# Bounding the indirect gather DMAs in flight, with the gather semaphores indexed by flight slot instead of by ring slot

A Trainium2 kernel in raw Bass, reviewed for correctness before it was run.

## The reference

~~~python
import numpy as np
import jax
import jax.numpy as jnp
def _softmax(x, axis=-1):
    return jax.nn.softmax(x, axis=axis)
def _gelu(x):
    return jax.nn.gelu(x, approximate=True)
def _silu(x):
    return jax.nn.silu(x)
def _sigmoid(x):
    return jax.nn.sigmoid(x)
def _layernorm(x, axis=-1, eps=1e-05):
    m = jnp.mean(x, axis=axis, keepdims=True)
    v = jnp.var(x, axis=axis, keepdims=True)
    return (x - m) / jnp.sqrt(v + eps)
def _scatter_add(tgt, idx, src, axis=0):
    return tgt.at[idx].add(src)
def _segment_sum(src, seg, n):
    return jax.ops.segment_sum(src, seg, n)
kernel_name = 'mk_dlrm_tower_d1_rec_r8_5889e6'
def setup_inputs(seed: int=0):
    np.random.seed(seed)
    _w = jnp.asarray
    def _rec_inputs():
        import jax
        import jax.numpy as jnp
        _tk = jax.random.key(seed)
        dense_ctx = jax.random.normal(jax.random.fold_in(_tk, 190), (512, 16), jnp.float32)
        ids = jnp.stack([jax.random.randint(jax.random.fold_in(_tk, 200 + f), (512,), 0, v, jnp.int32) for f, v in enumerate([1250, 1250, 12500, 1250, 12500, 1250, 12500, 1250, 1000, 12500, 125000, 1250, 1250, 12500, 12500, 125000, 1250, 1000, 1250, 125000, 1250, 1000, 1250, 12500, 1250, 1250, 1250, 1250, 1250, 1250, 1250, 1250])], axis=1)
        tbl_0 = 0.05 * jax.random.normal(jax.random.fold_in(_tk, 500 + 0), (1250, 64), jnp.float32)
        tbl_1 = 0.05 * jax.random.normal(jax.random.fold_in(_tk, 500 + 1), (1250, 64), jnp.float32)
        tbl_2 = 0.05 * jax.random.normal(jax.random.fold_in(_tk, 500 + 2), (12500, 64), jnp.float32)
        tbl_3 = 0.05 * jax.random.normal(jax.random.fold_in(_tk, 500 + 3), (1250, 64), jnp.float32)
        tbl_4 = 0.05 * jax.random.normal(jax.random.fold_in(_tk, 500 + 4), (12500, 64), jnp.float32)
        tbl_5 = 0.05 * jax.random.normal(jax.random.fold_in(_tk, 500 + 5), (1250, 64), jnp.float32)
        tbl_6 = 0.05 * jax.random.normal(jax.random.fold_in(_tk, 500 + 6), (12500, 64), jnp.float32)
        tbl_7 = 0.05 * jax.random.normal(jax.random.fold_in(_tk, 500 + 7), (1250, 64), jnp.float32)
        tbl_8 = 0.05 * jax.random.normal(jax.random.fold_in(_tk, 500 + 8), (1000, 64), jnp.float32)
        tbl_9 = 0.05 * jax.random.normal(jax.random.fold_in(_tk, 500 + 9), (12500, 64), jnp.float32)
        tbl_10 = 0.05 * jax.random.normal(jax.random.fold_in(_tk, 500 + 10), (125000, 64), jnp.float32)
        tbl_11 = 0.05 * jax.random.normal(jax.random.fold_in(_tk, 500 + 11), (1250, 64), jnp.float32)
        tbl_12 = 0.05 * jax.random.normal(jax.random.fold_in(_tk, 500 + 12), (1250, 64), jnp.float32)
        tbl_13 = 0.05 * jax.random.normal(jax.random.fold_in(_tk, 500 + 13), (12500, 64), jnp.float32)
        tbl_14 = 0.05 * jax.random.normal(jax.random.fold_in(_tk, 500 + 14), (12500, 64), jnp.float32)
        tbl_15 = 0.05 * jax.random.normal(jax.random.fold_in(_tk, 500 + 15), (125000, 64), jnp.float32)
        tbl_16 = 0.05 * jax.random.normal(jax.random.fold_in(_tk, 500 + 16), (1250, 64), jnp.float32)
        tbl_17 = 0.05 * jax.random.normal(jax.random.fold_in(_tk, 500 + 17), (1000, 64), jnp.float32)
        tbl_18 = 0.05 * jax.random.normal(jax.random.fold_in(_tk, 500 + 18), (1250, 64), jnp.float32)
        tbl_19 = 0.05 * jax.random.normal(jax.random.fold_in(_tk, 500 + 19), (125000, 64), jnp.float32)
        tbl_20 = 0.05 * jax.random.normal(jax.random.fold_in(_tk, 500 + 20), (1250, 64), jnp.float32)
        tbl_21 = 0.05 * jax.random.normal(jax.random.fold_in(_tk, 500 + 21), (1000, 64), jnp.float32)
        tbl_22 = 0.05 * jax.random.normal(jax.random.fold_in(_tk, 500 + 22), (1250, 64), jnp.float32)
        tbl_23 = 0.05 * jax.random.normal(jax.random.fold_in(_tk, 500 + 23), (12500, 64), jnp.float32)
        tbl_24 = 0.05 * jax.random.normal(jax.random.fold_in(_tk, 500 + 24), (1250, 64), jnp.float32)
        tbl_25 = 0.05 * jax.random.normal(jax.random.fold_in(_tk, 500 + 25), (1250, 64), jnp.float32)
        tbl_26 = 0.05 * jax.random.normal(jax.random.fold_in(_tk, 500 + 26), (1250, 64), jnp.float32)
        tbl_27 = 0.05 * jax.random.normal(jax.random.fold_in(_tk, 500 + 27), (1250, 64), jnp.float32)
        tbl_28 = 0.05 * jax.random.normal(jax.random.fold_in(_tk, 500 + 28), (1250, 64), jnp.float32)
        tbl_29 = 0.05 * jax.random.normal(jax.random.fold_in(_tk, 500 + 29), (1250, 64), jnp.float32)
        tbl_30 = 0.05 * jax.random.normal(jax.random.fold_in(_tk, 500 + 30), (1250, 64), jnp.float32)
        tbl_31 = 0.05 * jax.random.normal(jax.random.fold_in(_tk, 500 + 31), (1250, 64), jnp.float32)
        _rk = jax.random.fold_in(_tk, 7)
        W_top1 = 0.0606339 * jax.random.normal(jax.random.fold_in(_tk, 801), (272, 512), jnp.float32)
        W_top2 = 0.0441942 * jax.random.normal(jax.random.fold_in(_tk, 802), (512, 256), jnp.float32)
        W_top3 = 0.0625 * jax.random.normal(jax.random.fold_in(_tk, 803), (256, 1), jnp.float32)
        b_top1 = jnp.zeros((512,), jnp.float32)
        b_top2 = jnp.zeros((256,), jnp.float32)
        return (dense_ctx, ids, tbl_0, tbl_1, tbl_2, tbl_3, tbl_4, tbl_5, tbl_6, tbl_7, tbl_8, tbl_9, tbl_10, tbl_11, tbl_12, tbl_13, tbl_14, tbl_15, tbl_16, tbl_17, tbl_18, tbl_19, tbl_20, tbl_21, tbl_22, tbl_23, tbl_24, tbl_25, tbl_26, tbl_27, tbl_28, tbl_29, tbl_30, tbl_31, W_top1, b_top1, W_top2, b_top2, W_top3)
    dense_ctx, ids, tbl_0, tbl_1, tbl_2, tbl_3, tbl_4, tbl_5, tbl_6, tbl_7, tbl_8, tbl_9, tbl_10, tbl_11, tbl_12, tbl_13, tbl_14, tbl_15, tbl_16, tbl_17, tbl_18, tbl_19, tbl_20, tbl_21, tbl_22, tbl_23, tbl_24, tbl_25, tbl_26, tbl_27, tbl_28, tbl_29, tbl_30, tbl_31, W_top1, b_top1, W_top2, b_top2, W_top3 = _rec_inputs()
    def _L0_rec_setup():
        import jax, jax.numpy as jnp
        import numpy as np
        EMB_DIM = 64
        NUM_FIELDS = 32
        NUM_PAIRS = NUM_FIELDS * (NUM_FIELDS - 1) // 2
        D1 = 256
        BATCH = 256
        key = jax.random.key(seed)
        k1, k2, k3 = jax.random.split(key, 3)
        feat_emb = jax.random.normal(k1, (BATCH, NUM_FIELDS, EMB_DIM), dtype=jnp.float32)
        lim_k = float(np.sqrt(6.0 / (EMB_DIM + EMB_DIM)))
        kernel = jax.random.uniform(k2, (EMB_DIM, NUM_PAIRS, EMB_DIM), minval=-lim_k, maxval=lim_k, dtype=jnp.float32)
        lim_w = float(np.sqrt(6.0 / (NUM_PAIRS + D1)))
        W = jax.random.uniform(k3, (D1, NUM_PAIRS), minval=-lim_w, maxval=lim_w, dtype=jnp.float32)
        b = jnp.zeros((D1,), dtype=jnp.float32)
        return {'feat_emb': feat_emb, 'kernel': kernel, 'W': W, 'b': b}
    _L0_rec_all = _L0_rec_setup()
    _L0_rec_in = {k: v for k, v in _L0_rec_all.items() if k in ('kernel', 'W', 'b')}
    del _L0_rec_all
    return {'dense_ctx': dense_ctx, 'ids': ids, 'tbl_0': tbl_0, 'tbl_1': tbl_1, 'tbl_2': tbl_2, 'tbl_3': tbl_3, 'tbl_4': tbl_4, 'tbl_5': tbl_5, 'tbl_6': tbl_6, 'tbl_7': tbl_7, 'tbl_8': tbl_8, 'tbl_9': tbl_9, 'tbl_10': tbl_10, 'tbl_11': tbl_11, 'tbl_12': tbl_12, 'tbl_13': tbl_13, 'tbl_14': tbl_14, 'tbl_15': tbl_15, 'tbl_16': tbl_16, 'tbl_17': tbl_17, 'tbl_18': tbl_18, 'tbl_19': tbl_19, 'tbl_20': tbl_20, 'tbl_21': tbl_21, 'tbl_22': tbl_22, 'tbl_23': tbl_23, 'tbl_24': tbl_24, 'tbl_25': tbl_25, 'tbl_26': tbl_26, 'tbl_27': tbl_27, 'tbl_28': tbl_28, 'tbl_29': tbl_29, 'tbl_30': tbl_30, 'tbl_31': tbl_31, 'W_top1': W_top1, 'b_top1': b_top1, 'W_top2': W_top2, 'b_top2': b_top2, 'W_top3': W_top3, 'L0_rec_kernel': _L0_rec_in['kernel'], 'L0_rec_W': _L0_rec_in['W'], 'L0_rec_b': _L0_rec_in['b']}
def reference(dense_ctx, ids, tbl_0, tbl_1, tbl_2, tbl_3, tbl_4, tbl_5, tbl_6, tbl_7, tbl_8, tbl_9, tbl_10, tbl_11, tbl_12, tbl_13, tbl_14, tbl_15, tbl_16, tbl_17, tbl_18, tbl_19, tbl_20, tbl_21, tbl_22, tbl_23, tbl_24, tbl_25, tbl_26, tbl_27, tbl_28, tbl_29, tbl_30, tbl_31, W_top1, b_top1, W_top2, b_top2, W_top3, L0_rec_kernel, L0_rec_W, L0_rec_b):
    import jax
    import jax.numpy as jnp
    def _L0_rec_ref(feat_emb, kernel, W, b):
        import jax, jax.numpy as jnp
        import numpy as np
        EMB_DIM = 64
        NUM_FIELDS = 32
        NUM_PAIRS = NUM_FIELDS * (NUM_FIELDS - 1) // 2
        D1 = 256
        BATCH = 256
        num_fields = feat_emb.shape[1]
        rows, cols = np.triu_indices(num_fields, k=1)
        p = feat_emb[:, rows, :]
        q = feat_emb[:, cols, :]
        pij = jnp.einsum('bpe,dpe,bpd->bp', p, kernel, q)
        return pij @ W.T + b
    e = jnp.stack([tbl_0[ids[:, 0]], tbl_1[ids[:, 1]], tbl_2[ids[:, 2]], tbl_3[ids[:, 3]], tbl_4[ids[:, 4]], tbl_5[ids[:, 5]], tbl_6[ids[:, 6]], tbl_7[ids[:, 7]], tbl_8[ids[:, 8]], tbl_9[ids[:, 9]], tbl_10[ids[:, 10]], tbl_11[ids[:, 11]], tbl_12[ids[:, 12]], tbl_13[ids[:, 13]], tbl_14[ids[:, 14]], tbl_15[ids[:, 15]], tbl_16[ids[:, 16]], tbl_17[ids[:, 17]], tbl_18[ids[:, 18]], tbl_19[ids[:, 19]], tbl_20[ids[:, 20]], tbl_21[ids[:, 21]], tbl_22[ids[:, 22]], tbl_23[ids[:, 23]], tbl_24[ids[:, 24]], tbl_25[ids[:, 25]], tbl_26[ids[:, 26]], tbl_27[ids[:, 27]], tbl_28[ids[:, 28]], tbl_29[ids[:, 29]], tbl_30[ids[:, 30]], tbl_31[ids[:, 31]]], axis=1)
    z = _L0_rec_ref(e, L0_rec_kernel, L0_rec_W, L0_rec_b)
    z = z.reshape(z.shape[0], -1)
    h = jnp.concatenate([z, dense_ctx], axis=1)
    h = jnp.maximum(h @ W_top1 + b_top1, 0.0)
    h = jnp.maximum(h @ W_top2 + b_top2, 0.0)
    y = h @ W_top3
    return y
_drawn_inputs = setup_inputs
def setup_inputs(seed=0):
    import zlib
    import numpy as np
    out = dict(_drawn_inputs(seed))
    spreads = {'b_top1': (0.0, 0.1), 'b_top2': (0.0, 0.1), 'L0_rec_b': (0.0, 0.1)}
    factors = {'tbl_0': 3.544,
     'tbl_1': 3.084,
     'tbl_2': 3.098,
     'tbl_3': 3.146,
     'tbl_4': 3.324,
     'tbl_5': 3.166,
     'tbl_6': 3.274,
     'tbl_7': 3.158,
     'tbl_8': 3.543,
     'tbl_9': 3.114,
     'tbl_10': 3.307,
     'tbl_11': 3.13,
     'tbl_12': 3.101,
     'tbl_13': 3.432,
     'tbl_14': 3.234,
     'tbl_15': 3.398,
     'tbl_16': 3.589,
     'tbl_17': 3.242,
     'tbl_18': 3.342,
     'tbl_19': 3.062,
     'tbl_20': 3.251,
     'tbl_21': 3.523,
     'tbl_22': 3.643,
     'tbl_23': 2.97,
     'tbl_24': 3.563,
     'tbl_25': 3.021,
     'tbl_26': 3.108,
     'tbl_27': 3.375,
     'tbl_28': 3.229,
     'tbl_29': 3.384,
     'tbl_30': 3.373,
     'tbl_31': 3.405}
    for name, (base, spread) in spreads.items():
        noise = np.random.default_rng([zlib.crc32(name.encode()), seed]).standard_normal(out[name].shape)
        drawn = base * np.exp(spread * noise) if base else spread * noise
        out[name] = jnp.asarray(drawn.astype(out[name].dtype))
    for name, factor in factors.items():
        out[name] = (out[name] * factor).astype(out[name].dtype)
    return out
~~~

## The kernel before

This version passed the check below.

~~~python
from contextlib import ExitStack
import concourse.bass as bass
from concourse import mybir
F32 = mybir.dt.float32
U32 = mybir.dt.uint32
I32 = mybir.dt.int32
ALU = mybir.AluOpType
ACT = mybir.ActivationFunctionType
P = 128
BATCH = 512
FIELDS = 32
EMB = 64
D1 = 256
CTX = 16
H1, H2 = 512, 256
BT = BATCH // P
CHUNKS = FIELDS // 2
SET = 4
FIRST_FIELDS = [8, 17]
FIELD = FIRST_FIELDS + [f for f in range(FIELDS) if f not in FIRST_FIELDS]
V_ROWS = 125
PER = 8
RUN = 4
IOTA = 10
OH_RING = 8
GROUP = []
for c in range(CHUNKS):
    across = [(c, False, [[(i, 2 * c), (i, 2 * c + 1)] for i in (2 * a, 2 * a + 1)]) for a in range(c)]
    within = [(c, True, [[(2 * a + 1, 2 * a), (2 * a + 2, 2 * a + 3)] for a in (c - 3, c - 1)])] if c % SET == SET - 1 else []
    at = (1 - len(GROUP)) % RUN
    GROUP += across[:at] + within + across[at:]
GROUPS = len(GROUP)
NT = 2 * GROUPS
WITHIN = [g for g in range(GROUPS) if GROUP[g][1]]
FIRST_GROUP = [min(g for g in range(GROUPS) if GROUP[g][0] == c) if c else 0 for c in range(CHUNKS)]
BLOCK, BLOCK_OF = [], []
for g, (_, within, tiles) in enumerate(GROUP):
    BLOCK_OF.append(len(BLOCK))
    if within:
        BLOCK.append(((2 * g + 1, (1, ), tiles[1][1][0]), (2 * g, (0, ), tiles[0][0][0])))
        BLOCK.append(((2 * g, (1, ), tiles[0][1][0]), (2 * g + 1, (0, ), tiles[1][0][0])))
    else:
        BLOCK.append(((2 * g, (0, 1), tiles[0][0][0]), (2 * g + 1, (0, 1), tiles[1][0][0])))
BLOCKS = len(BLOCK)
KS = 8
SLICES = BLOCKS // KS
MATRICES = [BLOCK[s * KS + k][half] for s in range(SLICES) for half in range(2) for k in range(KS)]
NM = len(MATRICES)
FIRST_CHUNK = [min(GROUP[g][0] for g in range(GROUPS) if BLOCK_OF[g] >= s * KS) for s in range(SLICES)]
COLS = 4
SLOTS = 16
WINS = -(-NT // (COLS * SLOTS))
REDUCES = NT // COLS
CTX_ROWS = 96
K_EARLY = 4
DMA_ROWS = 112
T_RING = 3
PROD_RING = RUN + 2
G_RING = 8
LEAD = 3
HALF = BATCH // 2
def pair_index(i, j):
    return i * FIELDS - i * (i + 1) // 2 + (j - i - 1)
def reduced_after(g):
    return range(max(0, (g - RUN - 1) // 2), (g - 1) // 2) if g % RUN == 1 else range(0)
def plan():
    steps, chunks = [], 0
    for g in range(GROUPS):
        while chunks < CHUNKS and (chunks < 2 or g >= FIRST_GROUP[chunks] - min(LEAD, (chunks - 1) // 2)):
            steps.append(("fill", chunks))
            chunks += 1
        steps.append(("group", g))
    return steps
def build(nc, ids, ids_t, iota, pick, tables, kern, w_pairs, b_int, ctx_rows, w_ctx_rows, w1, b1, w2, b2, w3, ident, selector, out):
    steps = plan()
    with ExitStack() as ctx:
        def sb(name, shape, dt=F32):
            return ctx.enter_context(nc.sbuf_tensor(name, shape, dt))
        def sem(name):
            return ctx.enter_context(nc.semaphore(name))
        ids_sb = sb("ids_sb", [P, BT, FIELDS], U32)
        ids_bc = sb("ids_bc", [P, 2, BATCH], I32)
        iota_sb = sb("iota_sb", list(iota.shape))
        table_sb = sb("table_sb", [V_ROWS, 2, PER, EMB])
        one_hot = sb("one_hot", [V_ROWS, OH_RING, BATCH])
        gathered = sb("gathered", [P, G_RING, BT, 2 * EMB])
        x_sb = sb("x_sb", [P, CHUNKS, BATCH])
        own_sb = sb("own_sb", [P, SET // 2, BATCH])
        k_sb = sb("k_sb", [P, BLOCKS, P])
        prod = sb("prod", [P, PROD_RING, 2, BATCH])
        pair_sums = sb("pair_sums", [P, WINS, BATCH])
        ident_sb = sb("ident_sb", [P, P])
        sel_sb = sb("sel_sb", [P, 2 * 32 - 2])
        w_pairs_sb = sb("w_pairs_sb", [P, WINS, D1])
        ctx_sb = sb("ctx_sb", [P, BATCH])
        w_ctx_sb = sb("w_ctx_sb", [P, H1])
        w1_sb = sb("w1_sb", [P, D1 // P, H1])
        w2_sb = sb("w2_sb", [P, H1 // P, H2])
        w3_sb = sb("w3_sb", [P, H2 // P])
        w3_wide = sb("w3_wide", [P, H2 // P, 32])
        b_int_sb = sb("b_int_sb", [P, D1 // P])
        b1_sb = sb("b1_sb", [P, H1 // P])
        b2_sb = sb("b2_sb", [P, H2 // P])
        y_sb = sb("y_sb", [P, P])
        z_sb = own_sb[:, 0:2]
        h1_sb = prod[:, 0:2].rearrange("p a b n -> p (a b) n")
        h2_sb = prod[:, 2]
        t_ps = ctx.enter_context(nc.psum_tensor("t_ps", [P, T_RING, 2, BATCH], F32))
        tp_ps = ctx.enter_context(nc.psum_tensor("tp_ps", [P, BATCH], F32))
        sum_ps = ctx.enter_context(nc.psum_tensor("sum_ps", [P, BATCH], F32))
        z_ps = [tp_ps[:], t_ps[:, (GROUPS - 3) % T_RING, 1, :]]
        y_ps = t_ps[:, (GROUPS - 3) % T_RING, 0, 0:P]
        h1_ps = [t_ps[:, g % T_RING, h, :] for g in (GROUPS - 2, GROUPS - 1) for h in range(2)]
        h2_ps = [[bank[:, 0:HALF] for bank in banks] for banks in ((sum_ps, tp_ps), h1_ps[0:2])]
        ids_in = sem("ids_in")
        iota_in = sem("iota_in")
        picks_in = [sem(f"picks_in{f}") for f in range(2)]
        ident_in = sem("ident_in")
        late_in = sem("late_in")
        w3_cleared = sem("w3_cleared")
        w3_ready = sem("w3_ready")
        k_in = [sem(f"k_in{s}") for s in range(SLICES)]
        rows_in = [sem(f"rows_in{r}") for r in range(G_RING)]
        one_hot_ready = sem("one_hot_ready")
        one_hot_used = sem("one_hot_used")
        filled = sem("filled")
        x_ready = sem("x_ready")
        t_ready = sem("t_ready")
        prod_ready = sem("prod_ready")
        prod_used = sem("prod_used")
        window_kept = sem("window_kept")
        z_done = sem("z_done")
        z_kept_a = sem("z_kept_a")
        z_kept_v = sem("z_kept_v")
        h1_done = sem("h1_done")
        h1_kept_a = sem("h1_kept_a")
        h1_kept_v = sem("h1_kept_v")
        h2_done = sem("h2_done")
        h2_kept_a = sem("h2_kept_a")
        h2_kept_v = sem("h2_kept_v")
        y_done = sem("y_done")
        y_kept = sem("y_kept")
        stored = sem("stored")
        block = ctx.enter_context(nc.Block())
        LATE = [(w_pairs_sb[:], w_pairs), (w1_sb[:], w1[0:D1].rearrange("(k p) n -> p k n", p=P)),
                (w2_sb[:], w2.rearrange("(k p) n -> p k n", p=P)), (ctx_sb[0:CTX_ROWS], ctx_rows),
                (ctx_sb[CTX_ROWS:CTX_ROWS + CTX], ctx_rows[0:CTX]), (w_ctx_sb[0:CTX_ROWS], w_ctx_rows),
                (w_ctx_sb[CTX_ROWS:CTX_ROWS + CTX], w_ctx_rows[0:CTX]),
                (w3_sb[:], w3), (b_int_sb[:], b_int), (b1_sb[:], b1), (b2_sb[:], b2)]
        n_late = 16 * len(LATE)
        @block.sync
        def _(sp):
            sp.dma_start(ids_sb[:], ids.bitcast(U32).rearrange("(t p) f -> p t f", p=P)).then_inc(ids_in, 16)
            for f in range(2):
                field = FIRST_FIELDS[f]
                sp.dma_start(ids_bc[:, f, :], ids_t[field:field + 1, :].broadcast_to([P, BATCH])).then_inc(picks_in[f], 16)
            sp.dma_start(ident_sb[:], ident).then_inc(ident_in, 16)
            sp.dma_start(sel_sb[:], selector).then_inc(ident_in, 16)
            for s in range(SLICES):
                if s == 1:
                    sp.wait_ge(one_hot_ready, 2 * PER)
                if s == K_EARLY:
                    sp.wait_ge(filled, 3)
                    for dst, src in LATE:
                        sp.dma_start(dst, src).then_inc(late_in, 16)
                if s >= K_EARLY:
                    sp.wait_ge(filled, max(1, FIRST_CHUNK[s] - 3))
                for half in range(2):
                    n = (2 * s + half) * KS * P
                    sp.dma_start(k_sb[half * EMB:(half + 1) * EMB, KS * s:KS * (s + 1), :].rearrange("p g m -> p (g m)"),
                                 kern[:, n:n + KS * P]).then_inc(k_in[s], 16)
            sp.wait_ge(y_kept, 1)
            sp.dma_start(out.rearrange("(t n) a -> t (n a)", t=BT), y_sb[::32, :]).then_inc(stored, 16)
            sp.wait_ge(stored, 16)
        @block.gpsimd
        def _(pool):
            pool.memset(w3_wide[:], 0.0).then_inc(w3_cleared, 1)
            pool.wait_ge(ids_in, 16)
            for n in range(CHUNKS - 1):
                if n >= G_RING:
                    pool.wait_ge(filled, n - G_RING + 2)
                for f in range(2):
                    field = FIELD[2 * (n + 1) + f]
                    for t in range(BT):
                        pool.indirect_dma_start(
                            gathered[:, n % G_RING, t, f * EMB:(f + 1) * EMB], None, tables[field],
                            bass.IndirectOffsetOnAxis(ap=ids_sb[:, t, field:field + 1], axis=0),
                        ).then_inc(rows_in[n % G_RING], 16)
        @block.tensor
        def _(pe):
            def pick_rows():
                for r in range(PER):
                    for f in range(2):
                        pe.wait_ge(one_hot_ready, 2 * r + f + 1)
                        mm = pe.matmul(tp_ps[f * EMB:(f + 1) * EMB, :], table_sb[:, f, r, :],
                                       one_hot[:, (2 * r + f) % OH_RING, :], start=(r == 0), stop=(r == PER - 1))
                        mm.then_inc(filled if 2 * r + f == 2 * PER - 1 else one_hot_used, 1)
            def turn(c):
                n = c - 1
                if n == 0:
                    pe.wait_ge(ident_in, 32)
                pe.wait_ge(x_ready, 2 * c)
                pe.wait_ge(rows_in[n % G_RING], 2 * BT * 16 * (n // G_RING + 1))
                for t in range(BT):
                    mm = pe.transpose(tp_ps[:, t * P:(t + 1) * P], gathered[:, n % G_RING, t], ident_sb[:])
                mm.then_inc(filled, 1)
            def products(g):
                c, within, tiles = GROUP[g]
                k = BLOCK_OF[g]
                for s in range(SLICES):
                    if k <= s * KS < k + 1 + within:
                        pe.wait_ge(k_in[s], 32)
                if g >= T_RING:
                    pe.wait_ge(prod_ready, g - T_RING + 1)
                if g == FIRST_GROUP[c]:
                    pe.wait_ge(x_ready, 2 * (c + 1))
                t = t_ps[:, g % T_RING]
                low, high = slice(0, EMB), slice(EMB, P)
                if not within:
                    a = tiles[0][0][0] // 2
                    pe.matmul(t[:, 0, :], k_sb[low, k, :], x_sb[low, a, :], start=True, stop=True)
                    pe.matmul(t[:, 1, :], k_sb[high, k, :], x_sb[high, a, :], start=True, stop=True).then_inc(t_ready, 1)
                    return
                a = c - SET + 1
                pe.matmul(t[low, 0, :], k_sb[high, k, low], x_sb[high, a, :], start=True, stop=True)
                pe.matmul(t[high, 1, :], k_sb[low, k, high], x_sb[low, a + 3, :], start=True, stop=True)
                for q in reduced_after(g):
                    reduce(q)
                pe.matmul(t[low, 1, :], k_sb[high, k + 1, low], x_sb[high, a + 2, :], start=True, stop=True)
                pe.matmul(t[high, 0, :], k_sb[low, k + 1, high], x_sb[low, a + 1, :], start=True,
                          stop=True).then_inc(t_ready, 1)
            def reduce(q):
                w, k = q // SLOTS, q % SLOTS
                pe.wait_ge(prod_ready, 2 * q + 2)
                if k == 0 and w >= 1:
                    pe.wait_ge(window_kept, w)
                for j in range(COLS):
                    t = COLS * q + j
                    mm = pe.matmul(sum_ps[32 * j:32 * j + 32, :], sel_sb[:, 30 - 2 * k:62 - 2 * k],
                                   prod[:, (t // 2) % PROD_RING, t % 2, :], start=(k == 0),
                                   stop=(k == SLOTS - 1 or q == REDUCES - 1), tile_position=(0, 32 * j))
                mm.then_inc(prod_used, 1)
            def z_of(m, wins):
                for w in wins:
                    mm = pe.matmul(z_ps[m], w_pairs_sb[:, w, m * P:(m + 1) * P], pair_sums[:, w, :],
                                   start=(w == 0), stop=(w == WINS - 1))
                return mm
            for kind, n in steps:
                if kind == "fill":
                    if n:
                        turn(n)
                    else:
                        pick_rows()
                else:
                    products(n)
                    for q in reduced_after(n) if n not in WITHIN else ():
                        reduce(q)
            pe.wait_ge(late_in, n_late)
            pe.wait_ge(window_kept, WINS - 1)
            z_of(0, range(WINS - 1))
            pe.wait_ge(prod_ready, GROUPS - 2)
            z_of(1, range(WINS - 1))
            for q in range(REDUCES - RUN // 2, REDUCES):
                reduce(q)
            for n in range(H1 // P):
                rows = slice(32 * n, 32 * n + CTX)
                pe.matmul(h1_ps[n], w_ctx_sb[rows, n * P:(n + 1) * P], ctx_sb[rows, :], start=True, stop=False)
            pe.wait_ge(window_kept, WINS)
            for m in range(2):
                z_of(m, [WINS - 1]).then_inc(z_done, 1)
            for m in range(2):
                pe.wait_ge((z_kept_a, z_kept_v)[m], 1)
                for n in range(H1 // P):
                    mm = pe.matmul(h1_ps[n], w1_sb[:, m, n * P:(n + 1) * P], z_sb[:, m, :], start=False, stop=(m == 1))
                    if m == 1:
                        mm.then_inc(h1_done, 1)
            for half in range(2):
                part = slice(half * HALF, (half + 1) * HALF)
                for m in range(H1 // P):
                    if half == 0:
                        pe.wait_ge((h1_kept_a, h1_kept_v)[m % 2], m // 2 + 1)
                    for n in range(H2 // P):
                        mm = pe.matmul(h2_ps[half][n], w2_sb[:, m, n * P:(n + 1) * P], h1_sb[:, m, part],
                                       start=(m == 0), stop=(m == H1 // P - 1))
                        if m == H1 // P - 1:
                            mm.then_inc(h2_done, 1)
            pe.wait_ge(w3_ready, 1)
            for half in range(2):
                pe.wait_ge(h2_kept_a, half + 1)
                pe.wait_ge(h2_kept_v, half + 1)
                for m in range(H2 // P):
                    for t in (2 * half, 2 * half + 1):
                        mm = pe.matmul(y_ps[32 * t:32 * t + 32, :], w3_wide[:, m, :], h2_sb[:, m, t * P:(t + 1) * P],
                                       start=(m == 0), stop=(m == H2 // P - 1), tile_position=(0, 32 * t))
            mm.then_inc(y_done, 1)
        @block.scalar
        def _(act):
            for rows in (slice(0, DMA_ROWS), slice(DMA_ROWS, V_ROWS)):
                act.dma_start(iota_sb[rows], iota[rows]).then_inc(iota_in, 16)
            for f in range(2):
                table = tables[FIRST_FIELDS[f]].rearrange("(p r) e -> p (r e)", r=PER)
                for rows in (slice(0, DMA_ROWS), slice(DMA_ROWS, V_ROWS)):
                    act.dma_start(table_sb[rows, f].rearrange("p r e -> p (r e)"), table[rows]).then_inc(picks_in[f], 16)
            def keep_window(w):
                act.wait_ge(prod_used, min(SLOTS * (w + 1), REDUCES))
                act.copy(pair_sums[:, w, :], sum_ps[:]).then_inc(window_kept, 1)
            for kind, n in steps:
                if kind == "fill":
                    act.wait_ge(filled, n + 1)
                    act.copy(x_sb[:, n, :], tp_ps[:]).then_inc(x_ready, 1)
                    rows = slice(n % 2 * EMB, (n % 2 + 1) * EMB)
                    if n >= SET and n % SET == 0:
                        act.wait_ge(prod_ready, WITHIN[n // SET - 1] + 1)
                    act.copy(own_sb[rows, n % SET // 2, :], tp_ps[rows, :]).then_inc(x_ready, 1)
                else:
                    for q in reduced_after(n):
                        if q % SLOTS == SLOTS - 1:
                            keep_window(q // SLOTS)
            keep_window(WINS - 1)
            act.wait_ge(late_in, n_late)
            act.wait_ge(w3_cleared, 1)
            act.copy(w3_wide[:, :, 0:1], w3_sb[:].rearrange("p (m a) -> p m a", a=1)).then_inc(w3_ready, 1)
            act.wait_ge(z_done, 1)
            act.activation(z_sb[:, 0, :], z_ps[0], ACT.Identity, bias=b_int_sb[:, 0:1]).then_inc(z_kept_a, 1)
            for m in (0, 2):
                act.wait_ge(h1_done, m + 1)
                act.activation(h1_sb[:, m, :], h1_ps[m], ACT.Relu, bias=b1_sb[:, m:m + 1]).then_inc(h1_kept_a, 1)
            for half in range(2):
                part = slice(half * HALF, (half + 1) * HALF)
                act.wait_ge(h2_done, 2 * half + 1)
                act.activation(h2_sb[:, 0, part], h2_ps[half][0], ACT.Relu, bias=b2_sb[:, 0:1]).then_inc(h2_kept_a, 1)
            act.wait_ge(y_done, 1)
            act.copy(y_sb[:], y_ps).then_inc(y_kept, 1)
        @block.vector
        def _(dve):
            dve.wait_ge(iota_in, 32)
            for n in range(2 * PER):
                r, f = n // 2, n % 2
                if r == 0:
                    dve.wait_ge(picks_in[f], 48)
                if n >= OH_RING:
                    dve.wait_ge(one_hot_used, n - OH_RING + 1)
                dve.tensor_scalar(one_hot[:, n % OH_RING, :], ids_bc[0:V_ROWS, f, :], iota_sb[:, IOTA + r:IOTA + r + 1], None,
                                  ALU.is_equal).then_inc(one_hot_ready, 1)
            for g in range(GROUPS):
                c, within, _ = GROUP[g]
                dve.wait_ge(t_ready, g + 1)
                if g >= PROD_RING:
                    dve.wait_ge(prod_used, (g - PROD_RING) // 2 + 1)
                if within:
                    dve.wait_ge(x_ready, 2 * (c + 1))
                    q = own_sb[:]
                else:
                    dve.wait_ge(x_ready, 2 * c + 1)
                    q = x_sb[:, c:c + 1, :].broadcast_to([P, 2, BATCH])
                dve.tensor_tensor(prod[:, g % PROD_RING], t_ps[:, g % T_RING], q, ALU.mult).then_inc(prod_ready, 1)
            dve.wait_ge(late_in, n_late)
            dve.wait_ge(z_done, 2)
            dve.tensor_scalar(z_sb[:, 1, :], z_ps[1], b_int_sb[:, 1:2], None, ALU.add).then_inc(z_kept_v, 1)
            for m in (1, 3):
                dve.wait_ge(h1_done, m + 1)
                dve.tensor_scalar(h1_sb[:, m, :], h1_ps[m], b1_sb[:, m:m + 1], 0.0, ALU.add, ALU.max).then_inc(h1_kept_v, 1)
            for half in range(2):
                part = slice(half * HALF, (half + 1) * HALF)
                dve.wait_ge(h2_done, 2 * half + 2)
                dve.tensor_scalar(h2_sb[:, 1, part], h2_ps[half][1], b2_sb[:, 1:2], 0.0, ALU.add, ALU.max).then_inc(h2_kept_v, 1)
def kernel(**inputs):
    import numpy as np
    import concourse.bacc as bacc
    from concourse.bass_utils import run_bass_kernel_spmd
    kern = np.asarray(inputs["L0_rec_kernel"])
    w = np.asarray(inputs["L0_rec_W"])
    matrices = np.zeros((EMB, NM, 2, EMB), kern.dtype)
    for m, (t, halves, i) in enumerate(MATRICES):
        for h in halves:
            _, j = GROUP[t // 2][2][t % 2][h]
            a, b = FIELD[i], FIELD[j]
            pair = pair_index(min(a, b), max(a, b))
            matrices[:, m, h, :] = kern[:, pair, :].T if a < b else kern[:, pair, :]
    w_pairs = np.zeros((P, WINS, D1), w.dtype)
    for t in range(NT):
        for h in range(2):
            a, b = sorted(FIELD[i] for i in GROUP[t // 2][2][t % 2][h])
            q, k = t // COLS, t // COLS % SLOTS
            w_pairs[32 * (t % COLS) + 2 * k + h, q // SLOTS, :] = w[:, pair_index(a, b)]
    def three_times(rows):
        out = np.zeros((CTX_ROWS, rows.shape[1]), rows.dtype)
        for k in range(3):
            out[32 * k:32 * k + CTX] = rows
        return out
    selector = np.zeros((P, 62), np.float32)
    selector[0:EMB, 30] = 1
    selector[EMB:P, 31] = 1
    row_numbers = [np.arange(V_ROWS)[:, None] * per + np.arange(per) for per in (10, 8)]
    pick = np.zeros((P, 3 * EMB), np.float32)
    pick[np.arange(P), EMB + np.arange(P) % EMB] = 1
    arrays = {
        "ids_t": np.asarray(inputs["ids"]).T,
        "iota": np.concatenate(row_numbers, axis=1).astype(np.float32),
        "pick": pick,
        "ids": np.asarray(inputs["ids"]),
        **{f"tbl_{f}": np.asarray(inputs[f"tbl_{f}"]) for f in range(FIELDS)},
        "kern": matrices.reshape(EMB, NM * P),
        "w_pairs": w_pairs,
        "b_int": np.asarray(inputs["L0_rec_b"]).reshape(-1, P).T,
        "ctx_rows": three_times(np.asarray(inputs["dense_ctx"]).T),
        "w_ctx_rows": three_times(np.asarray(inputs["W_top1"])[D1:]),
        "w1": np.asarray(inputs["W_top1"]),
        "b1": np.asarray(inputs["b_top1"]).reshape(-1, P).T,
        "w2": np.asarray(inputs["W_top2"]),
        "b2": np.asarray(inputs["b_top2"]).reshape(-1, P).T,
        "w3": np.asarray(inputs["W_top3"]).reshape(-1, P).T,
        "ident": np.eye(P, dtype=np.float32),
        "selector": selector,
    }
    nc = bacc.Bacc("TRN2", target_bir_lowering=False, num_devices=1)
    arrays = {f"in_{name}": np.ascontiguousarray(a) for name, a in arrays.items()}
    aps = {name[3:]: nc.dram_tensor(name, a.shape, mybir.dt.from_np(a.dtype), kind="ExternalInput").ap()
           for name, a in arrays.items()}
    tables = [aps.pop(f"tbl_{f}") for f in range(FIELDS)]
    out = nc.dram_tensor("out_y", (BATCH, 1), F32, kind="ExternalOutput").ap()
    build(nc, tables=tables, out=out, **aps)
    return run_bass_kernel_spmd(nc, [arrays], core_ids=[0]).results[0]["out_y"]
~~~

## The change

The change caps the number of embedding-row gathers outstanding on the GpSimd queue at `FLIGHT = 4`. Each gather takes a running number `k` and signals `rows_in[k % FLIGHT]`. Before it is issued, the queue waits until the previous gather on that semaphore has landed. The TensorEngine then waits on all four semaphores for the total that covers every gather up to the chunk it is about to transpose.

~~~diff
--- before.py
+++ after.py
@@ -57,8 +57,9 @@
 T_RING = 3
 PROD_RING = RUN + 2
 G_RING = 8
 LEAD = 3
+FLIGHT = 4
 HALF = BATCH // 2
 def pair_index(i, j):
     return i * FIELDS - i * (i + 1) // 2 + (j - i - 1)
 def reduced_after(g):
@@ -119,9 +120,9 @@
         late_in = sem("late_in")
         w3_cleared = sem("w3_cleared")
         w3_ready = sem("w3_ready")
         k_in = [sem(f"k_in{s}") for s in range(SLICES)]
-        rows_in = [sem(f"rows_in{r}") for r in range(G_RING)]
+        rows_in = [sem(f"rows_in{r}") for r in range(FLIGHT)]
         one_hot_ready = sem("one_hot_ready")
         one_hot_used = sem("one_hot_used")
         filled = sem("filled")
         x_ready = sem("x_ready")
@@ -181,12 +182,15 @@
                     pool.wait_ge(filled, n - G_RING + 2)
                 for f in range(2):
                     field = FIELD[2 * (n + 1) + f]
                     for t in range(BT):
+                        k = (2 * n + f) * BT + t
+                        if k >= FLIGHT:
+                            pool.wait_ge(rows_in[k % FLIGHT], 16 * (k // FLIGHT))
                         pool.indirect_dma_start(
                             gathered[:, n % G_RING, t, f * EMB:(f + 1) * EMB], None, tables[field],
                             bass.IndirectOffsetOnAxis(ap=ids_sb[:, t, field:field + 1], axis=0),
-                        ).then_inc(rows_in[n % G_RING], 16)
+                        ).then_inc(rows_in[k % FLIGHT], 16)
         @block.tensor
         def _(pe):
             def pick_rows():
                 for r in range(PER):
@@ -199,9 +203,10 @@
                 n = c - 1
                 if n == 0:
                     pe.wait_ge(ident_in, 32)
                 pe.wait_ge(x_ready, 2 * c)
-                pe.wait_ge(rows_in[n % G_RING], 2 * BT * 16 * (n // G_RING + 1))
+                for rows in rows_in:
+                    pe.wait_ge(rows, 16 * (n + 1) * 2 * BT // FLIGHT)
                 for t in range(BT):
                     mm = pe.transpose(tp_ps[:, t * P:(t + 1) * P], gathered[:, n % G_RING, t], ident_sb[:])
                 mm.then_inc(filled, 1)
             def products(g):
~~~

## The check

The check is the build for the chip, then a run in the instruction-level simulator with its race detector on. The run must end, and the outputs must be finite and agree with the reference within bounds. The ways it can end:

A. it passes
B. a data race: two accesses to the same memory (SBUF, PSUM or DRAM) that nothing orders, a PSUM bank conflict among them
C. a semaphore race: a wait that different increments can meet, or an increment or clear that is not ordered with a wait and can change what the wait sees
D. deadlock or hang: instructions wait on each other for ever, whether the build finds the cycle, the simulator stops, or the run times out
E. NaN or inf turns up in an output or on the way
F. wrong values: finite, but they differ from the reference by more than the check allows
G. a read of memory that was never written or still holds another tile's data, or an access out of bounds
H. the build refuses the kernel: no space, an operand or instruction that the hardware rules do not allow, or a check of the builder such as low-precision accumulation
I. the chip stops the program with an error

## The review, before the run

Only the producer and consumer of `gathered`, and the semaphores between them, have changed. The riskiest items come first.

**Increments against waits on `rows_in`.** With `BT = 4` and `FLIGHT = 4`, `k = (2 * n + f) * BT + t` gives `k % FLIGHT = t` and `k // FLIGHT = 2n + f`. Semaphore t therefore receives exactly one gather per (n, f), each worth 16.

After chunk n, each semaphore has had 2(n+1) gathers, so it stands at 32(n+1). The PE waits for `16 * (n + 1) * 2 * BT // FLIGHT`. Evaluated left to right this is 128(n+1)//4 = 32(n+1), which is exact. For n = 0 it is 32, from k = t and k = 4 + t. For n = 14 it is 480, from 30 gathers. All four semaphores are waited on, so all eight gathers of the chunk are covered.

**Can a different increment meet a wait?** Semaphores are now shared across consecutive chunks, and gathers of chunk n+1 can be issued before the PE has waited for chunk n. That would be unsafe if two gathers on one semaphore could overlap, because partial completions would add up.

They cannot overlap. `pool.wait_ge(rows_in[k % FLIGHT], 16 * (k // FLIGHT))` requires all k//4 earlier gathers on that semaphore to have fully landed before gather k is issued. For example, k = 4 waits for 16, k = 8 for 32 and k = 119 for 464. Each semaphore carries at most one gather in flight, so value 32(n+1) is reached only by completion of gather (n, f=1, t). The DMA page of the Trainium skill asks for this arrangement: one semaphore per in-flight slot.

Later increments only raise the count, and all the waits are `>=`. Nothing clears these semaphores.

**Happens-before for the data.** Gather (n, 0, t) completes, the pool waits, gather (n, 1, t) is issued and completes, and the PE waits on it. Both halves of `gathered[:, n % G_RING, t]` are thus ordered before the transpose.

**Reuse of `gathered`.** Slot n % 8 is overwritten for n >= 8 after `pool.wait_ge(filled, n - G_RING + 2)`. Chunk n-8 is read by `turn(n-7)`, whose last transpose raises `filled` to n-6, which equals n-8+2. This is correct and unchanged.

**Deadlock.** The new pool wait depends only on gathers already issued earlier on the same queue, and those need nothing further. The first four gathers have no such wait. The pool's `filled` wait for chunk n needs `turn(n-7)`, which needs only chunk n-8, issued long before. There is no cycle. Slower gathers delay `filled`, `x_ready` and the SP's kernel-slice loads, but add no edge back to the pool.

**Checked and safe.**
- `ids_sb` is still guarded by `ids_in` before the first gather.
- `k` and `rows` are local names, and no outer name that is needed is shadowed.
- No remaining `rows_in[... G_RING]` index could run past the four-entry list.
- Four fewer semaphores are allocated.
- The count limit rises from 256 to 480. The earlier version already waited for 256, so an 8-bit limit is ruled out.
- Up to six standalone waits precede the first transpose of `turn(1)`. They are separate instructions.
- Shapes, offsets, dtypes, PSUM banks and arithmetic are untouched, so numerics are identical.

**Least trusted place.** The pair to trust least is the pool's serialising wait and the PE's intermediate wait on a semaphore that keeps rising. Previously, increments past a PE wait were held back by `filled`; now they are not. The same pattern already exists on `x_ready` and `prod_ready`, where the producer runs ahead of monotone waits. Here each DMA increment is chained through the pool wait, so the value that meets each wait is unique.

Chances: A 93%, B 1.5%, C 2.5%, D 1%, E 0.3%, F 0.5%, G 0.4%, H 0.6%, I 0.2%.

Forecast: A.

## The result

The version passed the check. It also gave the right result on a Trainium2 chip.

## An earlier try

An earlier version of this change failed with a semaphore race:

~~~text
SemaphoreRace: Pool (I-135) waits for semaphore $124 rows_in0 >= 16, which can be met by Pool (I-123) (incremented it to 16) and also by Pool (I-132) (incremented it to 64): on hardware the wait may pass after either.
~~~

From that version to this one:

~~~diff
--- before.py
+++ after.py
@@ -121,7 +121,7 @@
         w3_cleared = sem("w3_cleared")
         w3_ready = sem("w3_ready")
         k_in = [sem(f"k_in{s}") for s in range(SLICES)]
-        rows_in = [sem(f"rows_in{r}") for r in range(G_RING)]
+        rows_in = [sem(f"rows_in{r}") for r in range(FLIGHT)]
         one_hot_ready = sem("one_hot_ready")
         one_hot_used = sem("one_hot_used")
         filled = sem("filled")
@@ -176,9 +176,6 @@
         @block.gpsimd
         def _(pool):
             pool.memset(w3_wide[:], 0.0).then_inc(w3_cleared, 1)
-            def landed(k):
-                n = k // (2 * BT)
-                pool.wait_ge(rows_in[n % G_RING], 16 * (n // G_RING * 2 * BT + k % (2 * BT) + 1))
             pool.wait_ge(ids_in, 16)
             for n in range(CHUNKS - 1):
                 if n >= G_RING:
@@ -188,11 +185,11 @@
                     for t in range(BT):
                         k = (2 * n + f) * BT + t
                         if k >= FLIGHT:
-                            landed(k - FLIGHT)
+                            pool.wait_ge(rows_in[k % FLIGHT], 16 * (k // FLIGHT))
                         pool.indirect_dma_start(
                             gathered[:, n % G_RING, t, f * EMB:(f + 1) * EMB], None, tables[field],
                             bass.IndirectOffsetOnAxis(ap=ids_sb[:, t, field:field + 1], axis=0),
-                        ).then_inc(rows_in[n % G_RING], 16)
+                        ).then_inc(rows_in[k % FLIGHT], 16)
         @block.tensor
         def _(pe):
             def pick_rows():
@@ -207,7 +204,8 @@
                 if n == 0:
                     pe.wait_ge(ident_in, 32)
                 pe.wait_ge(x_ready, 2 * c)
-                pe.wait_ge(rows_in[n % G_RING], 2 * BT * 16 * (n // G_RING + 1))
+                for rows in rows_in:
+                    pe.wait_ge(rows, 16 * (n + 1) * 2 * BT // FLIGHT)
                 for t in range(BT):
                     mm = pe.transpose(tp_ps[:, t * P:(t + 1) * P], gathered[:, n % G_RING, t], ident_sb[:])
                 mm.then_inc(filled, 1)
~~~

## Which parts matter

Each of these was run through the same check:

- the change without its part at lines 123 to 123 (from `rows_in = [sem(f"rows_in{r}") for r in range(G_RING)]`) of the kernel before: deadlocked ("DeadlockException: Deadlock detected! / simulate(): machine quiescent with 17 timeline(s) still parked — deadlock: /   core 0 I-1626: parked on SemWait { wait: SyncWait { sync_type: semaphore, id: 134, ant_name: Some("filled"), wait_mode: sem_ge_imm, wait_value: Some(2), wait_reg: None }, receive_overhead_ns: 8 }")
- the change without its part at lines 188 to 188 (from `).then_inc(rows_in[n % G_RING], 16)`) of the kernel before: was refused by the build ("IndexError: list index out of range /   line 427, in kernel: build(nc, tables=tables, out=out, **aps) /   line 176, in build: @block.gpsimd")
- the change without its part at lines 203 to 203 (from `pe.wait_ge(rows_in[n % G_RING], 2 * BT * 16 * (n // G_RING + 1))`) of the kernel before: was refused by the build ("IndexError: list index out of range /   line 426, in kernel: build(nc, tables=tables, out=out, **aps) /   line 193, in build: @block.tensor")

## Why

**The semaphores `rows_in`.** Each of the four now belongs to a flight slot. `BT` and `FLIGHT` are both 4, so `k = (2 * n + f) * BT + t` gives `k % FLIGHT` equal to t and `k // FLIGHT` equal to 2n + f. Each semaphore gets two gathers per chunk, each worth 16.

Before gather k, from k = 4 on, the GpSimd queue runs `pool.wait_ge(rows_in[k % FLIGHT], 16 * (k // FLIGHT))`. That count is the sum of every earlier gather on that semaphore, so at most one gather per semaphore is in flight. The increments form a chain through the queue's own waits, and only one gather's completion can bring a semaphore up to a given multiple of 16.

**What the earlier try decides.** It signalled `rows_in[n % G_RING]`, so all eight gathers of a chunk shared one semaphore, and several of them could be in flight together.

At k = 4 it called `landed(0)`, a wait for 16 on `rows_in[0]`. Gathers 0 to 3 had been issued with no wait between them and raise that semaphore to 16, 32, 48 and 64. The tool named the first and last of these values: the wait "can be met by Pool (I-123) (incremented it to 16) and also by Pool (I-132) (incremented it to 64)". A count of 16 there cannot say that gather 0 landed.

The DMA page of the Trainium skill gives the cause. A DMA runs on up to 16 engines that finish independently and each add 1, so increments of two DMAs in flight can fill the count between them. Moving to one semaphore per slot, together with its waits, removed the report.

The version before the change also put eight unordered gathers on one semaphore, and it passed. It waited only for their total, 128 per round, which nothing short of all eight can reach. Asking the same semaphore for a partial sum is what broke the earlier try.

**The consumer.** `pe.wait_ge(rows, 16 * (n + 1) * 2 * BT // FLIGHT)` comes to 32(n + 1) on each semaphore. Gather (n, f = 1, t) brings semaphore t to that value, and gather (n, f = 0, t) had already landed by then. Waiting on all four covers the eight gathers of the chunk.

**The runs with a part left out.**
- With the list left at `G_RING` entries, the TensorEngine's loop also waits for 32 on entries 4 to 7, which nothing increments. That loop stands in `turn(1)` before the transposes that raise `filled` to 2. ScalarE's wait at fill 1 and GpSimd's wait at n = 8 both ask for `filled` >= 2, so both would wait for the TensorEngine. The report shows a parked wait for that value; it does not name the engine.
- With the old index left on the increment or on the TensorEngine's wait, `n % G_RING` reaches 4 in a list of four. The build stops with "IndexError: list index out of range".

**Reuse of `gathered`.** `pool.wait_ge(filled, n - G_RING + 2)` is unchanged. For n = 8 it asks for 2, which `turn(1)` gives after reading chunk 0.

**Not settled.** Leaving out the new GpSimd wait was not run. By the count, gathers k and k + 4 could then overlap on one semaphore, and the TensorEngine's wait would be ambiguous. Other values of `FLIGHT` were not run either. The division is exact for 1, 2, 4 and 8; with 3, the first chunk's wait would be 42, which is no multiple of 16. No run shows whether the cap makes the kernel faster.

## On a chip

The version also gave the right result on a Trainium2 chip, so little about correctness is left open beyond timings and inputs that run did not meet. The DMA page of the Trainium skill reports stale reads on trn2, in one test program, when two DMAs in flight share one semaphore and a wait asks for the first; the code keeps to one gather in flight per semaphore. What the cap does to speed rests on nothing shown.

## The review in hindsight

The review forecast a pass, and the version passed. The deciding step was asking whether partial increments of two gathers could add up on one semaphore, and closing that with the line `pool.wait_ge(rows_in[k % FLIGHT], 16 * (k // FLIGHT))`: "Each semaphore carries at most one gather in flight". The earlier try failed for want of exactly this property, so the suspicion was aimed at the right place.

Its check that no `rows_in[... G_RING]` index remained matches the two build refusals in the runs with a part left out. It noted that all four semaphores are waited on, but did not say that the loop `for rows in rows_in` ties the list's length to the slots actually incremented. The run with eight entries shows that this dependence is a real one.

The deadlock paragraph says `turn(n-7)` needs "only chunk n-8". That holds for the gathers; `turn` also waits on `x_ready`, a path the change leaves as it was.

## What to carry to other kernels

When a wait for the total of several DMAs becomes a wait for one of them, check how many DMAs can be in flight on that semaphore. A total can be safe where a partial sum on the same semaphore is a race. Give each in-flight slot its own semaphore and wait for its previous DMA before issuing the next. When the indexing of a semaphore list changes, change the list's length, the increments and every wait together, since here the length, the increments and the TensorEngine's wait, each left behind in turn, gave a deadlock or a build error.
